# A change to a kernel

A Trainium2 kernel in raw Bass. Each change is traced through the code before it is run; then its result is given, and at the end why.

## The inputs

From the reference program:

~~~python
kernel_name = 'mk_xattn_ffn_d2_seqx_r8_48dc53'
~~~

The reference program's inputs, by name, type and shape:

~~~text
x: float32 [32, 100, 256]
ctx_2048: float32 [32, 1444, 256]
mask_BxSxS2_ff0: float32 [32, 100, 1444]
L0_xattn_Wq: float32 [256, 256]
L0_xattn_bq: float32 [256]
L0_xattn_Wk: float32 [256, 256]
L0_xattn_bk: float32 [256]
L0_xattn_Wv: float32 [256, 256]
L0_xattn_bv: float32 [256]
L0_xattn_Wo: float32 [256, 256]
L0_xattn_bo: float32 [256]
L0_ffn_lut: float32 [16]
L0_ffn_gate_idx: int32 [688, 256]
L0_ffn_up_idx: int32 [688, 256]
L0_ffn_down_idx: int32 [256, 688]
L1_xattn_wq: float32 [256, 256]
L1_xattn_bq: float32 [256]
L1_xattn_wk: float32 [256, 256]
L1_xattn_bk: float32 [256]
L1_xattn_wv: float32 [256, 256]
L1_xattn_bv: float32 [256]
L1_xattn_wo: float32 [256, 256]
L1_xattn_bo: float32 [256]
L1_ffn_Wr: float32 [256, 12]
L1_ffn_br: float32 [12]
L1_ffn_w1: float32 [12, 256, 640]
L1_ffn_b1: float32 [12, 640]
L1_ffn_w2: float32 [12, 640, 256]
L1_ffn_b2: float32 [12, 256]
L1_ffn_Wp1: float32 [256, 128]
L1_ffn_bp1: float32 [128]
L1_ffn_Wp2: float32 [128, 1]
L1_ffn_bp2: float32 [1]
~~~

## The kernel

This version passes the check below. Parts that the changes do not touch are left out, as marked.

~~~python
from contextlib import ExitStack
import numpy as np
import concourse.bass as bass
from concourse import mybir
F32 = mybir.dt.float32
BF16 = mybir.dt.bfloat16
I32 = mybir.dt.int32
ALU = mybir.AluOpType
ACT = mybir.ActivationFunctionType
AX = mybir.AxisListType
B, S, D = 32, 100, 256
T = 1444
KT = -(-T // 128)
TP = KT * 128
LAST = T - (KT - 1) * 128
H, HD = 16, 16
NP = H // 2
INTER, IT = 688, 6
LUT = 16
E, HID, HT = 12, 640, 5
TOPK = 3
EPS_LN, EPS_Q = 1e-5, 1e-8
MAGIC = 1.5 * 2.0 ** 23
G = NP * KT // 2
TERMS = [(k, *p) for k in range(2) for p in ((0, 0), (0, 1), (1, 0))]
SPLITS = {22 + 6 * (i // 2) + 2 * (i % 2): i for i in range(6)}
LAG = 3
VW = 2 * HD + 1
MC = 482
NB1 = B - 1
FIRST = 3
CHUNK = {g: i for i, g in enumerate((0, 3, 5, 8, 10, 13, 16, 19, 22, 25, 28, 31))}
HALF_END = 41
K_IN = 19
M_MAIN = 15
SIDE_UNITS = (26, 38)
def pieces(l, side):
    at = {g: [] for g in range(G)}
    if side:
        for u in range(24):
            at[K_IN + u * (HALF_END - K_IN) // 24].append(u)
        for u in range(24, SIDE_UNITS[l]):
            at[HALF_END + (u - 24) * (G - HALF_END) // max(SIDE_UNITS[l] - 24, 1)].append(u)
    else:
        n = 48 - SIDE_UNITS[l]
        for i in range(n):
            at[i * M_MAIN // n].append(SIDE_UNITS[l] + i)
    return at
FOLD_1, TURN_1 = M_MAIN, 17
FOLD_0, TURN_0 = HALF_END, 42
MASK_AT = (6, 12, 18)
FFN_AT, FFN_DONE = (14, 20, 23), (16, 21, 24)
UNITS = [[pieces(l, side) for side in range(2)] for l in range(2)]
def wait(eng, sem, value):
    if isinstance(value, int) and value <= 0:
        return
    eng.wait_ge(sem, value)
def exists(b):
    return not isinstance(b, int) or 0 <= b < B
def before(layer, b):
    if not isinstance(b, int):
        return (1, b - 2) if layer == 0 else (0, b + 1)
    if layer == 0:
        return (1, b - 2) if b >= 2 else ((0, b - 1) if b == 1 else None)
    return (0, b + 1) if b < NB1 else (1, b - 1)
def count_before(layer, b, per, k):
    p = before(layer, b)
    return (0, 0) if p is None else (p[0], p[1] * per + k + 1)
class Link:
    def __init__(self, eng, sem, per, b):
        self.eng, self.sem, self.per, self.b, self.k = eng, sem, per, b, 0
    def __call__(self, ins):
        self.k += 1
        ins.then_inc(self.sem, 1)
        self.eng.wait_ge(self.sem, self.b * self.per + self.k)
    def end(self):
        assert self.k == self.per, (self.k, self.per)
def build(nc, a, out):
    with ExitStack() as ctx:
        def sem(name):
            return ctx.enter_context(nc.semaphore(name))
        def sems(name):
            return [sem(f"{name}_l{i}") for i in range(2)]
        program(nc, a, out, ctx, sem, sems)
def program(nc, a, out, ctx, sem, sems):
    def sb(stack, name, shape, dt):
        return stack.enter_context(nc.sbuf_tensor(name, shape, dt))
    x2_dram = nc.dram_tensor("x2_dram", (B, S, D), F32, kind="Internal").ap()
    x3_dram = nc.dram_tensor("x3_dram", (B, S, D), F32, kind="Internal").ap()
    ident = sb(ctx, "ident", [128, 128], F32)
    identb = sb(ctx, "identb", [128, 128], BF16)
    half_neg = sb(ctx, "half_neg", [128, 32], F32)
    bank = [ctx.enter_context(nc.psum_tensor(f"bank{i}", [128, 512], F32)) for i in range(8)]
    p1 = ExitStack()
    ctx_t = sb(p1, "ctx_t", [128, 2, TP], F32)
    c_parts = sb(p1, "c_parts", [128, 2, 2, TP], BF16)
    k_parts = sb(p1, "k_parts", [128, 2, 2, TP], BF16)
    khat = [sb(p1, f"khat{i}", [128, NP, TP], BF16) for i in range(2)]
    vhat = [sb(p1, f"vhat{i}", [128, KT, H, VW], BF16) for i in range(2)]
    qhat = [sb(p1, f"qhat{i}", [128, NP, 2, S], BF16) for i in range(2)]
    q_parts = [sb(p1, f"q_parts{i}", [128, 2, 2, S], BF16) for i in range(2)]
    zeros3 = sb(p1, "zeros3", [3, NP, S], BF16)
    probs = sb(p1, "probs", [128, 4, 432], F32)
    rest = sb(p1, "rest", [128, 4, 432], BF16)
    mask_sb = sb(p1, "mask_sb", [S, TP], F32)
    ident2 = sb(p1, "ident2", [S, 2 * S], F32)
    wk = [sb(p1, f"wk{i}", [128, 2, 2, D], BF16) for i in range(2)]
    wv = [sb(p1, f"wv{i}", [128, 2, 2, D], BF16) for i in range(2)]
    mask_chk = sb(p1, "mask_chk", [S, T], F32)
    mask_abs = sb(p1, "mask_abs", [S, 3], F32)
    mask_any = sb(p1, "mask_any", [1, 1], F32)
    mask_flag = sb(p1, "mask_flag", [1, 1], I32)
# ... lines 113 to 166 left out
    X = sb(p2, "X", [S, B, D], F32)
    Y = sb(p2, "Y", [S, B, D], F32)
    acc = sb(p2, "acc", [S, B, D], F32)
    YT = sb(p2, "YT", [128, 2, B * S], F32)
# ... lines 171 to 219 left out
    chk_in, chk_abs, flag_mm, flag_ready = (sem(n) for n in ("chk_in", "chk_abs", "flag_mm", "flag_ready"))
# ... lines 221 to 225 left out
    m_tr = [sems(f"max_tr{h}") for h in range(2)]
    m_split = [sems(f"max_split{h}") for h in range(2)]
    m_rows = [sems(f"max_rows{h}") for h in range(2)]
    m_link = sems("max_link")
# ... lines 230 to 255 left out
    def rows(ap, n):
        return ap.partition_broadcast(n)
    def group(g):
        return g // (KT // 2), 2 * (g % (KT // 2))
# ... lines 260 to 266 left out
    def _(sp):
        def hold(sem, value):
            wait(sp, sem, value)
            if not isinstance(value, int):
                sp.sem_inc(tick, 1)
        n = [0]
        def w(dst, src):
            n[0] += 1
            sp.dma_start(dst, src).then_inc(attn_weights, 16)
# ... lines 276 to 294 left out
        def load_ctx(l, b):
            pl, v = count_before(l, b, 6, 5)
            hold(c_lo[pl], v)
            src = a["ctxT"][b].rearrange("(k p) t -> p k t", p=128)
            sp.dma_start(ctx_t[:, :, 0:T], src).then_inc(ctx_ready[l], 16)
            sp.dma_start(ctx_t[:, :, T:TP], src[:, :, 0:TP - T]).then_inc(ctx_ready[l], 16)
        def load_qhat(l, b):
            hold(dv["q0lo" if l == 0 else "q1lo"], b + 1)
            hold(sc_done[l], b * G)
            if isinstance(b, int) and b == 0:
                sp.wait_ge(const_ready, N_CONST)
            for s in range(2):
# ... lines 307 to 311 left out
        def load_khat(l, b):
            for s in range(2):
                hold(kv_lo[l], b * 12 + 3 * s + 3)
                if s == 0:
                    hold(sc_done[l], b * G)
                    if isinstance(b, int) and b == 0:
                        sp.wait_ge(const_ready, N_CONST)
                        sp.wait_ge(lut_done, 1)
# ... lines 320 to 322 left out
        def load_max(l, b, h):
            hold(m_split[h][l], b + 1)
            hold(m_mm[l], b * 48 + 24 * (h + 1))
            for s in range(2):
                p = 64 * s + 3 * HD
                sp.dma_start(qhat[l][p:p + 3, 4 * h:4 * h + 4, s, :],
                             m_parts[h][12 * s:12 * s + 12, :]).then_inc(m_rows[h][l], 16)
# ... lines 330 to 397 left out
        def expert(n, p):
            sp.dma_start(w1[p][:, :, :], a["w1"][n].rearrange("(k p) o -> p k o", p=128)).then_inc(w_in[p], 16)
            sp.dma_start(w2[p][:, :, :], a["w2"][n].rearrange("(k p) o -> p k o", p=128)).then_inc(w_in[p], 16)
            sp.dma_start(b1[p][:, :], a["b1"][n]).then_inc(w_in[p], 16)
# ... lines 402 to 412 left out
    def _(te):
# ... lines 414 to 427 left out
        def scores(l, b, g, masked):
            j, t = group(g)
            if g >= 2:
                te.wait_ge(exp_done[l], b * G + g - 1)
            else:
                pl, v = count_before(l, b, G, G - 2 + g)
                wait(te, exp_done[pl], v)
            if g == 0:
                te.wait_ge(qhat_ready[l], 16 * 8 * (b + 1))
                te.wait_ge(khat_ready[l], 16 * 6 * (b + 1))
            if g % (G // 2) == 0:
                te.wait_ge(m_rows[g // (G // 2)][l], 16 * 2 * (b + 1))
            for n in range(2):
                o = sc_bank[g % 2][:, n * 2 * S:(n + 1) * 2 * S]
                if masked:
                    te.matmul(o, mask_sb[:, (t + n) * 128:(t + n + 1) * 128], ident2[:, :], start=True, stop=False)
                last = te.matmul(o, khat[l][:, j, (t + n) * 128:(t + n + 1) * 128],
                                 qhat[l][:, j, :, :].rearrange("p s q -> p (s q)"), start=not masked, stop=True)
            last.then_inc(sc_done[l], 1)
        def values(l, b, g):
            j, t = group(g)
            te.wait_ge(res_done[l], b * G + g + 1)
            if g % (KT // 2) == 0:
                if j >= 2:
                    te.wait_ge(o_evac[l], b * NP + j - 1)
                else:
                    pl, v = count_before(l, b, NP, NP - 2 + j)
                    wait(te, o_evac[pl], v)
            pb = probs[:, g % 4, :].bitcast(BF16)
            for s in range(2):
                o = o_bank[j % 2][:, s * VW:(s + 1) * VW]
                for n in range(2):
                    r = LAST if t + n == KT - 1 else 128
                    c = (2 * n + s) * S
                    v = vhat[l][0:r, t + n, s * NP + j, :]
                    te.matmul(o, pb[0:r, 2 * c + 1:2 * c + 256:2], v, start=(t + n == 0 and s == 0),
                              stop=False, skip_group_check=True)
                    last = te.matmul(o, rest[0:r, g % 4, c:c + 128], v, start=False,
                                     stop=(t + n == KT - 1), skip_group_check=True)
            last.then_inc(pv_done[l], 1)
        def chunk(l, b, i, half):
            if half:
                pass
            elif i == 0:
                te.wait_ge(c_lo[l], 6 * (b + 1))
                pl, v = count_before(l, b, 12, 11)
                wait(te, kv_lo[pl], v)
            else:
                te.wait_ge(kv_lo[l], b * 12 + i)
            if i < 6:
                s, c = i // 3, i % 3
                for n, (k, pw, pc) in list(enumerate(TERMS))[3 * half:3 * half + 3]:
                    last = te.matmul(kv_bank[:, :], wk[l][:, pw, k, s * 128:s * 128 + 128],
                                     c_parts[:, pc, k, c * 512:c * 512 + 512], start=(n == 0), stop=(n == 5))
            else:
                t = 2 * (i - 6) + half
                for n, (k, pw, pc) in enumerate(TERMS):
                    last = te.matmul(kv_bank[:, half * D:(half + 1) * D], c_parts[:, pc, k, t * 128:t * 128 + 128],
                                     wv[l][:, pw, k, :], start=(n == 0), stop=(n == 5))
            if half:
                last.then_inc(k_mm[l], 1)
        def maxima(l, b, u, masked):
# ... lines 490 to 507 left out
        def max_turn(l, b, h):
            te.wait_ge(m_fold[h][l], b + 1)
            te.transpose(chb[0:24, 0:S], m_nat[h][:, :, :, :].rearrange("q s k j -> q (s k j)"),
                         identb[0:S, 0:S]).then_inc(m_tr[h][l], 1)
        def turn(src, key, to=None, idn=None):
            for k in range(2):
                last = te.transpose((to or ch)[:, k * S:(k + 1) * S], src[:, k * 128:k * 128 + 128],
                                    (idn or ident)[0:S, 0:S])
            last.then_inc(pe[key], 1)
        def product(xT, wt, key, n=2):
            for k in range(n):
                last = te.matmul(ch[0:S, 0:D], xT[:, k, :], wt[:, k, :], start=(k == 0), stop=(k == n - 1))
            last.then_inc(pe[key], 1)
        def chain_a(b, g):
            post, prep = b - 2, b + 1
            if exists(post):
                if g == 7:
                    te.wait_ge(dv["o1i"], post + 1)
                    turn(q_int, "o1T", chb, identb)
                if g == 9:
                    te.wait_ge(cp["o1T"], post + 1)
                    product(qT, wo1, "wo1")
            if exists(prep):
                if g == 12:
                    te.wait_ge(dv["y0"], prep + 1)
                    turn(y, "q0T")
                if g == 14:
                    te.wait_ge(cp["q0T"], prep + 1)
                    product(yT, wq0, "q0")
                if g == 19:
                    te.wait_ge(dv["q0n"], prep + 1)
                    if exists(b):
                        te.wait_ge(m_split[1][0], b + 1)
                    turn(q_nat, "q0N")
        def chain_b(b, g):
            if not exists(b):
                return
            if g == 6:
                te.wait_ge(o_norm[0], b + 1)
                turn(o_n, "oT")
            if g == 8:
                te.wait_ge(cp["oT"], b + 1)
                product(yT, wo0, "wo")
            if g == 12:
                te.wait_ge(dv["y1"], b + 1)
                turn(y, "y1T")
            if g in FFN_AT:
                f = FFN_AT.index(g)
                if f == 0:
                    te.wait_ge(cp["y1T"], b + 1)
                    if isinstance(b, int) and b == 0:
                        te.wait_ge(lut_done, 1)
                else:
                    te.wait_ge(dv[f"h{f - 1}"], b + 1)
                if f == 1 and exists(b - 1):
                    te.wait_ge(m_split[1][1], b)
                for n in range(2):
                    for m, wt in enumerate((gate_w, up_w)):
                        for k in range(2):
                            last = te.matmul(ch[:, (2 * n + m) * S:(2 * n + m + 1) * S],
                                             wt[:, k, (2 * f + n) * 128:(2 * f + n + 1) * 128], yT[:, k, :],
                                             start=(k == 0), stop=(k == 1))
                last.then_inc(pe[f"ffn{f}"], 1)
            if g == 26:
                te.wait_ge(dv["h2"], b + 1)
                product(hbuf, down_w, "down", IT)
            if g == 31:
                te.wait_ge(dv["q1i"], b + 1)
                turn(q_int, "q1T", chb, identb)
            if g == 33:
                te.wait_ge(cp["q1T"], b + 1)
                product(qT, wq1, "q1")
            if g == 36:
                te.wait_ge(dv["q1n"], b + 1)
                turn(q_nat, "q1N")
            if g == 39:
                te.wait_ge(chk_abs, 3 * b + 3)
                te.wait_ge(dv["q1lo"], b + 1)
                te.matmul(ch[0:1, 0:3], ones_col[0:S, :], mask_abs[:, :], start=True, stop=True).then_inc(flag_mm, 1)
        def slot(prev, main, side, chain, b, masked, bank_read):
            (pl, pb), (ml, mb), (sl, sb_) = prev, main, side
            for g in range(G):
                if exists(mb):
                    scores(ml, mb, g, masked and ml == 1)
                if exists(pb) and g < LAG:
                    values(pl, pb, G - LAG + g)
                if exists(mb) and g >= LAG:
                    values(ml, mb, g - LAG)
                for job, units in ((main, UNITS[ml][0]), (side, UNITS[sl][1])):
                    if exists(job[1]):
                        for u in units[g]:
                            maxima(*job, u, masked and job[0] == 1)
                if exists(mb) and g == TURN_1:
                    key, done = bank_read
                    if exists(done):
                        te.wait_ge(dv[key], done + 1)
                    max_turn(ml, mb, 1)
                if exists(sb_):
                    for half in range(2):
                        if g - half in CHUNK:
                            chunk(sl, sb_, CHUNK[g - half], half)
                    if g == TURN_0:
                        max_turn(sl, sb_, 0)
                chain(b, g)
        def slots(b, masked):
            slot((1, b - 2), (0, b), (1, b - 1), chain_a, b, masked, ("q0n", b + 1))
            slot((0, b), (1, b - 1), (0, b + 1), chain_b, b, masked, ("h0", b))
        def iteration(b):
            if not exists(b - 1):
                slots(b, False)
                return
            te.wait_ge(flag_ready, b)
            te.sem_inc(tick, 1)
            flag = te.value_load(mask_flag[0:1, 0:1], min_val=0, max_val=1)
            with te.If(flag > 0):
                slots(b, True)
            with te.Else():
                slots(b, False)
        for b in range(-1, FIRST):
            iteration(b)
        with te.Fori(FIRST, NB1) as b:
            iteration(b)
        for b in (NB1, B, B + 1):
            iteration(b)
        te.wait_ge(e["y"], 1)
        for b in range(B):
            wait(te, e["yT"], b - 3)
            for k in range(2):
                last = te.transpose(bank[b % 4][:, k * S:(k + 1) * S], Y[:, b, k * 128:k * 128 + 128], ident[0:S, 0:S])
            last.then_inc(e["yT_mm"], 1)
        te.wait_ge(e_in, 16 * N_SMALL)
        te.wait_ge(e["yT"], B)
        for b in range(B):
            for k in range(2):
                last = te.matmul(bank[4][0:S, b * E:(b + 1) * E], YT[:, k, b * S:(b + 1) * S], wr[:, k, :],
                                 start=(k == 0), stop=(k == 1))
        last.then_inc(e["logits"], 1)
        te.wait_ge(e["sums_in"], 1)
        te.matmul(bank[5][0:S, 0:2 * E], onesS[:, :], cms[:, :, :].rearrange("p a e -> p (a e)"),
                  start=True, stop=True).then_inc(e["sums"], 1)
        te.wait_ge(e["gates"], 1)
        for b in range(B):
            if b % 4 == 0:
                wait(te, e["gT"], b // 4 - 1)
            last = te.transpose(bank[b // 4 % 2][0:E, (b % 4) * S:(b % 4 + 1) * S], gt[:, :, b], ident[0:S, 0:S])
            if b % 4 == 3:
                last.then_inc(e["gT_mm"], 1)
        for b in range(B):
            if b % 4 == 0:
                te.wait_ge(e["gT"], b // 4 + 1)
            if b % 2 == 0:
                wait(te, e["init"], b // 2 - 1)
            last = te.matmul(bank[6 + b // 2 % 2][0:S, (b % 2) * D:(b % 2 + 1) * D], gT[:, b, :], b2_s[:, :],
                             start=True, stop=True)
            if b % 2 == 1:
                last.then_inc(e["init_mm"], 1)
        te.wait_ge(e["init"], B // 2)
        def hidden(n, p, tb):
            for i in range(HT):
                m = tb * HT + i
                wait(te, h_done, n * 40 + m - 3)
                for k in range(2):
                    last = te.matmul(bank[m % 4][:, 0:4 * S], w1[p][:, k, i * 128:i * 128 + 128],
                                     YT[:, k, tb * 4 * S:(tb + 1) * 4 * S], start=(k == 0), stop=(k == 1))
                last.then_inc(h_mm, 1)
        def back(n, p, tb):
            te.wait_ge(h_done, n * 40 + tb * HT + HT)
            for q in range(4):
                b = tb * 4 + q
                wait(te, y_acc, n * B + b - 3)
                for i in range(HT):
                    last = te.matmul(bank[4 + q][0:S, 0:D], hid[tb % 2][:, i, q * S:(q + 1) * S], w2[p][:, i, :],
                                     start=(i == 0), stop=(i == HT - 1))
                last.then_inc(y_mm, 1)
        def experts(i):
            for p in range(2):
                n = 2 * i + p
                te.wait_ge(w_in[p], 48 * (i + 1))
                for tb in range(8):
                    hidden(n, p, tb)
                    if tb:
                        back(n, p, tb - 1)
                back(n, p, 7)
# ... lines 691 to 707 left out
    def _(ac):
# ... lines 709 to 712 left out
        def exps(l, b, g):
            ac.wait_ge(sc_done[l], b * G + g + 1)
            if g >= 4:
                ac.wait_ge(pv_done[l], b * G + g - 3)
            else:
                pl, v = count_before(l, b, G, G - 4 + g)
                wait(ac, pv_done[pl], v)
            nc.scalar.activation(probs[:, g % 4, 0:4 * S], sc_bank[g % 2][:, 0:4 * S], ACT.Exp).then_inc(exp_done[l], 1)
        def evac(l, b, j):
            if j == 0:
                wait(ac, o_norm[l], b)
            ac.wait_ge(pv_done[l], b * G + (KT // 2) * (j + 1))
            nc.scalar.activation(o_raw[l][:, j, :, :].rearrange("p s c -> p (s c)"),
                                 o_bank[j % 2][0:S, 0:2 * VW], ACT.Copy).then_inc(o_evac[l], 1)
        def high(l, b, i):
            ac.wait_ge(k_mm[l], b * 12 + i + 1)
            if i < 6:
                s, c = i // 3, i % 3
                if c == 0:
                    pl, v = count_before(l, b, 96, 95)
                    wait(ac, khat_ready[pl], v)
                nc.scalar.activation(k_parts[:, s, 0, c * 512:c * 512 + 512], kv_bank[:, :], ACT.Identity,
                                     bias=bk[l][:, s:s + 1]).then_inc(k_hi[l], 1)
            else:
                t = 2 * (i - 6)
                wait(ac, pv_done[l], b * G)
                nc.scalar.activation(vhat[l][:, t:t + 2, :, 0:HD],
                                     kv_bank[:, :].rearrange("p (n h d) -> p n h d", n=2, h=H),
                                     ACT.Copy).then_inc(k_hi[l], 1)
        def c_high(l, b, i):
            c, k = i // 2, i % 2
            if i == 0:
                ac.wait_ge(ctx_ready[l], 32 * (b + 1))
            if k == 0:
                pl, v = count_before(l, b, 12, 7 + 2 * c)
                wait(ac, k_mm[pl], v)
            nc.scalar.activation(c_parts[:, 0, k, c * 512:c * 512 + 512], ctx_t[:, k, c * 512:c * 512 + 512],
                                 ACT.Copy).then_inc(c_hi[l], 1)
        def copy_T(key, b, dst, src=None):
            ac.wait_ge(pe[key], b + 1)
            nc.scalar.activation(dst[:, :, :].rearrange("p k q -> p (k q)"), (ch if src is None else src)[:, 0:2 * S],
                                 ACT.Copy).then_inc(cp[key], 1)
        def q_high(l, key, b):
            ac.wait_ge(pe[key], b + 1)
            wait(ac, qhat_ready[l], 16 * 8 * b)
            nc.scalar.activation(q_parts[l][:, :, 0, :], ch[:, 0:2 * S].rearrange("p (s q) -> p s q", s=2),
                                 ACT.Copy, scale=1.0 / HD ** 0.5).then_inc(cp[key], 1)
        def chain_a(b, g):
            post, prep = b - 2, b + 1
            if exists(post) and g == 8:
                copy_T("o1T", post, qT, chb)
            if exists(prep):
                if g == 13:
                    copy_T("q0T", prep, yT)
                if g == 20:
                    q_high(0, "q0N", prep)
        def chain_b(b, g):
            if not exists(b):
                return
            if g == 7:
                copy_T("oT", b, yT)
            if g == 13:
                copy_T("y1T", b, yT)
            if g - 1 in FFN_AT:
                f = FFN_AT.index(g - 1)
                ac.wait_ge(pe[f"ffn{f}"], b + 1)
                nc.scalar.activation(ex[:, :, :], ch[:, 0:4 * S].rearrange("p (n m q) -> p n m q", n=2, m=2)[:, :, 0, :],
                                     ACT.Exp, scale=-1.0).then_inc(cp[f"ffn{f}"], 1)
            if g == 32:
                copy_T("q1T", b, qT, chb)
            if g == 37:
                q_high(1, "q1N", b)
        def slot(prev, main, side, chain, b):
            (pl, pb), (ml, mb), (sl, sb_) = prev, main, side
            for g in range(G):
                if exists(sb_) and g - 2 in CHUNK:
                    high(sl, sb_, CHUNK[g - 2])
                if exists(mb):
                    exps(ml, mb, g)
                if exists(pb) and g == LAG:
                    evac(pl, pb, NP - 1)
                if exists(mb) and g >= 9 and (g - 9) % 6 == 0:
                    evac(ml, mb, (g - 9) // 6)
                chain(b, g)
                if exists(mb + 1) and g in SPLITS:
                    c_high(ml, mb + 1, SPLITS[g])
        def slot_a(b):
            slot((1, b - 2), (0, b), (1, b - 1), chain_a, b)
        def slot_b(b):
            slot((0, b), (1, b - 1), (0, b + 1), chain_b, b)
        slot_a(-1)
        slot_b(-1)
        for b in range(FIRST):
            slot_a(b)
            slot_b(b)
        with ac.Fori(FIRST, NB1) as b:
            slot_a(b)
            slot_b(b)
        for b in (NB1, B):
            slot_a(b)
            slot_b(b)
        slot_a(B + 1)
        for b in range(B):
            ac.wait_ge(e["yT_mm"], b + 1)
            nc.scalar.activation(YT[:, :, b * S:(b + 1) * S], bank[b % 4][:, 0:2 * S].rearrange("p (k q) -> p k q", k=2),
                                 ACT.Copy).then_inc(e["yT"], 1)
        ac.wait_ge(e["exp_in"], 1)
        nc.scalar.activation(pr[:, :, :], lg[:, :, :], ACT.Exp).then_inc(e["exp"], 1)
        ac.wait_ge(e["exp_in"], 2)
        nc.scalar.activation(ex3[:, :, :], ew[:, :, :], ACT.Exp).then_inc(e["exp"], 1)
        for c in range(B // 4):
            ac.wait_ge(e["gT_mm"], c + 1)
            nc.scalar.activation(gT[:, 4 * c:4 * c + 4, :].rearrange("e b q -> e (b q)"), bank[c % 2][0:E, 0:4 * S],
                                 ACT.Copy).then_inc(e["gT"], 1)
        for c in range(B // 2):
            ac.wait_ge(e["init_mm"], c + 1)
            nc.scalar.activation(acc[:, 2 * c:2 * c + 2, :].rearrange("q b d -> q (b d)"), bank[6 + c % 2][0:S, :],
                                 ACT.Copy).then_inc(e["init"], 1)
        def experts(i):
            for p in range(2):
                n = 2 * i + p
                ac.wait_ge(w_in[p], 48 * (i + 1))
                for tb in range(8):
                    wait(ac, y_mm, n * B + (tb - 1) * 4)
                    for k in range(HT):
                        m = tb * HT + k
                        ac.wait_ge(h_mm, n * 40 + m + 1)
                        nc.scalar.activation(hid[tb % 2][:, k, :], bank[m % 4][:, 0:4 * S], ACT.Relu,
                                             bias=b1[p][:, k:k + 1]).then_inc(h_done, 1)
        experts(0)
        with ac.Fori(1, E // 2) as i:
            experts(i)
        ac.wait_ge(e["pool_mm"], 1)
        nc.scalar.activation(pooled[:, :, :].rearrange("p k b -> p (k b)"), bank[0][:, 0:2 * B], ACT.Copy,
                             scale=1.0 / S).then_inc(e["pool"], 1)
        ac.wait_ge(e["hp_mm"], 1)
        nc.scalar.activation(hp[:, :], bank[1][:, 0:B], ACT.Relu, bias=bp1[:, 0:1]).then_inc(e["hp"], 1)
        ac.wait_ge(e["z_mm"], 1)
        nc.scalar.activation(fac[:, :], bank[2][0:S, 0:B], ACT.Exp, scale=-1.0, bias=nbp2[:, 0:1]).then_inc(e["z_exp"], 1)
    @block.gpsimd
    def _(po):
        po.memset(ident[:, :], 0.0).then_inc(pool_pro, 1)
        po.memset(identb[:, :], 0.0).then_inc(pool_pro, 1)
        po.wait_ge(pool_pro, 2)
        for m in (ident, identb):
            po.affine_select(out=m[:, :], in_=m[:, :], compare_op=ALU.not_equal, fill=1.0, base=0,
                             pattern=[[-1, 128]], channel_multiplier=1).then_inc(pool_pro, 1)
        po.wait_ge(pool_pro, 4)
        for l in range(2):
            po.memset(vhat[l][:, :, :, VW - 1:VW], 1.0).then_inc(const_ready, 1)
            po.memset(qhat[l][:, :, :, :], 0.0).then_inc(const_ready, 1)
        po.memset(probs[:, :, 4 * S:432], 0.0).then_inc(const_ready, 1)
        po.memset(rest[:, :, 4 * S:432], 0.0).then_inc(const_ready, 1)
        po.memset(mask_sb[:, T:TP], 0.0).then_inc(const_ready, 1)
        po.memset(zeros3[:, :, :], 0.0).then_inc(const_ready, 1)
        po.memset(half_neg[:, :], -0.5).then_inc(const_ready, 1)
        po.wait_ge(w_split, 1)
        po.memset(khat[0][:, :, :], 1.0).then_inc(const_ready, 1)
        def residual(l, b, g):
            po.wait_ge(exp_done[l], b * G + g + 1)
            hi = probs[:, g % 4, :].bitcast(BF16)[:, 1:2 * 4 * S:2]
            po.tensor_tensor(rest[:, g % 4, 0:4 * S], probs[:, g % 4, 0:4 * S], hi, ALU.subtract).then_inc(res_done[l], 1)
        def power(key, b):
            po.wait_ge(ln_var[key], b + 1)
            po.tensor_tensor(rstd[:, :], veps[:, :], half_neg[0:S, 0:1], ALU.pow).then_inc(ln_rstd[key], 1)
        def chain_a(b, g):
            if exists(b + 1) and g == 7:
                power("q0", b + 1)
        def chain_b(b, g):
            if exists(b):
                if g == 10:
                    power("ffn", b)
                if g == 28:
                    power("q1", b)
        def slot(main, chain, b):
            for g in range(G):
                if exists(main[1]):
                    residual(main[0], main[1], g)
                chain(b, g)
        for g in range(G):
            chain_a(-1, g)
        slot((1, -2), chain_b, -1)
        for b in range(FIRST):
            slot((0, b), chain_a, b)
            slot((1, b - 1), chain_b, b)
        with po.Fori(FIRST, NB1) as b:
            slot((0, b), chain_a, b)
            slot((1, b - 1), chain_b, b)
        for b in (NB1, B):
            slot((0, b), chain_a, b)
            slot((1, b - 1), chain_b, b)
        slot((0, B + 1), chain_a, B + 1)
        po.wait_ge(e["var"], 1)
        po.tensor_tensor(rst[:, :], var[:, :], half_neg[0:S, 0:B], ALU.pow).then_inc(e["rstd"], 1)
    @block.vector
    def _(ve):
        k = [0]
        def link(ins):
            k[0] += 1
            ins.then_inc(dve_link, 1)
            ve.wait_ge(dve_link, k[0])
        ve.wait_ge(pool_pro, 4)
        for i in range(2):
            ve.tensor_copy(ident2[:, i * S:(i + 1) * S], ident[0:S, 0:S]).then_inc(const_ready, 1)
        ve.memset(ones_col[:, :], 1.0).then_inc(const_ready, 1)
        ve.wait_ge(attn_weights, 16 * N_DMA)
        for l in range(2):
            for m, dst in enumerate((wk[l], wv[l])):
                link(ve.tensor_copy(dst[:, 0, :, :], w_stage[2 * l + m]))
                last = ve.tensor_tensor(dst[:, 1, :, :], w_stage[2 * l + m], dst[:, 0, :, :], ALU.subtract)
        last.then_inc(w_split, 1)
        link(ve.tensor_reduce(w_amax[:, :].rearrange("p (m k) -> p m k", m=2), w_nat[:, :, :, :], AX.X, ALU.max,
                              apply_absolute_value=True))
        link(ve.tensor_scalar(w_s[:, :], w_amax[:, :], 1.0 / 127.0, EPS_Q, ALU.mult, ALU.max))
        link(ve.reciprocal(w_rs[:, :], w_s[:, :]))
        for r in range(4):
            m, c = r // 2, r % 2
            link(ve.tensor_scalar(w_t[:, m, c, :], w_nat[:, m, c, :], w_rs[:, r:r + 1], MAGIC, ALU.mult, ALU.add))
        wt = w_t.rearrange("p m k c -> p m (k c)")
        link(ve.tensor_scalar(wt, wt, -MAGIC, 127.0, ALU.add, ALU.min))
        link(ve.tensor_scalar(w_int.rearrange("p m k c -> p m (k c)"), wt, -127.0, None, ALU.max))
        ve.tensor_copy(w_sb[:, :, :], w_s[:, :].rearrange("p (r u) -> p r u", u=1).to_broadcast([128, 4, S])).then_inc(wq_int, 1)
        ve.wait_ge(wq_tr, 1)
        for m in range(2):
            last = ve.tensor_copy(sw_r[m][:, :], kv_bank[0:S, m * D:(m + 1) * D])
        last.then_inc(wq_ready, 1)
        link(ve.memset(gate_w[:, :, :], 0.0))
        link(ve.memset(up_w[:, :, :], 0.0))
        link(ve.memset(down_w[:, :, :], 0.0))
        dn = idx_d.rearrange("p j c -> p (j c)").rearrange("p (i o) -> p i o", o=D)
        tm = term.rearrange("p j c -> p (j c)").rearrange("p (i o) -> p i o", o=D)
        full, tail = INTER // 128, INTER % 128
        for idx, tr, dst in ((idx_g[:, :, 0:INTER], term[:, :, 0:INTER], gate_w[:, :, 0:INTER]),
# ... lines 946 to 957 left out
        def reduce_unit(l, b, u):
            hu, c = u // 3, u % 3
            j, s = hu // 2, hu % 2
            h, jj = j // 4, j % 4
            ve.wait_ge(m_mm[l], b * 48 + u + 1)
            ve.tensor_reduce(mx3[:, h, s * 4 + jj, c:c + 1], mx_bank[u % 2][0:S, 0:min(MC, T - c * MC)],
                             AX.X, ALU.max).then_inc(m_red[l], 1)
        def fold(l, b, h):
            ln = Link(ve, m_link[l], 10, b)
            ln.k = 5 * h
            ve.wait_ge(m_red[l], b * 48 + 24 * (h + 1))
            part = [m_nat[h][:, :, k, :] for k in range(3)]
            neg, r1 = (t[:, :].rearrange("q (s j) -> q s j", s=2) for t in (m_neg, m_r1))
            ln(ve.tensor_reduce(mx[:, h, :], mx3[:, h, :, :], AX.X, ALU.max))
            ln(ve.tensor_scalar(m_neg[:, :], mx[:, h, :], -1.0, None, ALU.mult))
            ln(ve.tensor_copy(part[0], neg))
            ln(ve.tensor_tensor(r1, neg, part[0], ALU.subtract))
            ln(ve.tensor_copy(part[1], r1))
            assert ln.k == 5 * h + 5
            ve.tensor_tensor(part[2], r1, part[1], ALU.subtract).then_inc(m_fold[h][l], 1)
        def split(l, b, h):
            ve.wait_ge(m_tr[h][l], b + 1)
            prev = before(l, b)
            if prev is not None:
                wait(ve, m_rows[h][prev[0]], 16 * 2 * (prev[1] + 1))
            ve.tensor_copy(m_parts[h][:, :], chb[0:24, 0:S]).then_inc(m_split[h][l], 1)
        def low(l, b, i):
            ve.wait_ge(k_hi[l], b * 12 + i + 1)
            if i < 6:
                s, c = i // 3, i % 3
                ve.scalar_tensor_tensor(k_parts[:, s, 1, c * 512:c * 512 + 512], kv_bank[:, :], bk[l][:, s:s + 1],
                                        k_parts[:, s, 0, c * 512:c * 512 + 512], ALU.add, ALU.subtract).then_inc(kv_lo[l], 1)
            else:
                t = 2 * (i - 6)
                ve.tensor_tensor(vhat[l][:, t:t + 2, :, HD:2 * HD], kv_bank[:, :].rearrange("p (n h d) -> p n h d", n=2, h=H),
                                 vhat[l][:, t:t + 2, :, 0:HD], ALU.subtract).then_inc(kv_lo[l], 1)
        def c_low(l, b, i):
            c, k = i // 2, i % 2
            ve.wait_ge(c_hi[l], 6 * b + i + 1)
            ve.tensor_tensor(c_parts[:, 1, k, c * 512:c * 512 + 512], ctx_t[:, k, c * 512:c * 512 + 512],
                             c_parts[:, 0, k, c * 512:c * 512 + 512], ALU.subtract).then_inc(c_lo[l], 1)
        def normalise(ln, l, b):
            ve.wait_ge(o_evac[l], (b + 1) * NP)
            ln(ve.reciprocal(rec[:, :, :], o_raw[l][:, :, :, 2 * HD]))
            on = o_n[:, :].rearrange("p (s j d) -> p j s d", s=2, j=NP)
            ln(ve.tensor_tensor(on, o_raw[l][:, :, :, 0:HD], o_raw[l][:, :, :, HD:2 * HD], ALU.add))
            ln(ve.tensor_tensor(on, on, rec[:, :, :].rearrange("p j (s u) -> p j s u", u=1).to_broadcast([S, NP, 2, HD]), ALU.mult))
            ve.tensor_tensor(o_n[:, :], o_n[:, :], bv_r[l][:, :], ALU.add).then_inc(o_norm[l], 1)
        def norm_stats(ln, src, key):
            ln(ve.bn_stats(stats[:, :], src[:, :]))
            ve.sem_inc(tick, 1)
            ln(ve.bn_aggr(mv[:, :], stats[:, :]))
            ve.tensor_scalar(veps[:, :], mv[:, 1:2], EPS_LN, None, ALU.add).then_inc(ln_var[key], 1)
        def norm_apply(src, key, b, done):
            ve.wait_ge(ln_rstd[key], b + 1)
            return ve.tensor_scalar(y[:, :], src[:, :], mv[:, 0:1], rstd[:, 0:1], ALU.subtract, ALU.mult)
        def quantise(ln, src, done):
            ln(ve.tensor_reduce(amax[:, :], src[:, :], AX.X, ALU.max, apply_absolute_value=True))
            ln(ve.tensor_scalar(s_q[:, :], amax[:, :], 1.0 / 127.0, EPS_Q, ALU.mult, ALU.max))
            ln(ve.reciprocal(rs_q[:, :], s_q[:, :]))
            ln(ve.tensor_scalar(t1[:, :], src[:, :], rs_q[:, 0:1], MAGIC, ALU.mult, ALU.add))
            ln(ve.tensor_scalar(t1[:, :], t1[:, :], -MAGIC, 127.0, ALU.add, ALU.min))
            ve.tensor_scalar(q_int[:, :], t1[:, :], -127.0, None, ALU.max).then_inc(done, 1)
        def q_low(l, key, b, done):
            ve.wait_ge(cp[key], b + 1)
            ve.scalar_tensor_tensor(q_parts[l][:, :, 1, :], ch[:, 0:2 * S].rearrange("p (s q) -> p s q", s=2),
                                    1.0 / HD ** 0.5, q_parts[l][:, :, 0, :], ALU.mult, ALU.subtract).then_inc(done, 1)
        state = {}
        def chain_a(b, g):
            post, prep = b - 2, b + 1
            if exists(post):
                if g == 4:
                    state["ln"] = Link(ve, lk["post1"], L_POST1, post)
                    normalise(state["ln"], 1, post)
                    ve.wait_ge(o_norm[1], post + 1)
                    quantise(state["ln"], o_n, dv["o1i"])
                if g == 10:
                    ln = state["ln"]
                    ve.wait_ge(pe["wo1"], post + 1)
                    ln(ve.scalar_tensor_tensor(t1[:, :], ch[0:S, 0:D], s_q[:, 0:1], sw_r[1][:, :], ALU.mult, ALU.mult))
                    ln(ve.tensor_tensor(t1[:, :], t1[:, :], bo_r[1][:, :], ALU.add))
                    ve.wait_ge(x2_in_s, 16 * (post + 1))
                    wait(ve, x3_out, 16 * post)
                    ve.tensor_tensor(x3[:, :], x2_in[:, :], t1[:, :], ALU.add).then_inc(dv["x3"], 1)
                    ln.end()
            if exists(prep):
                if g == 6:
                    state["lnq"] = Link(ve, lk["qprep0"], 2, prep)
                    ve.wait_ge(x_q_in, 16 * (prep + 1))
                    norm_stats(state["lnq"], x_q, "q0")
                    state["lnq"].end()
                if g == 11:
                    norm_apply(x_q, "q0", prep, None).then_inc(dv["y0"], 1)
                if g == 15:
                    ve.wait_ge(pe["q0"], prep + 1)
                    ve.tensor_tensor(q_nat[:, :], ch[0:S, 0:D], bq_r[0][:, :], ALU.add).then_inc(dv["q0n"], 1)
                if g == 21:
                    q_low(0, "q0N", prep, dv["q0lo"])
        def chain_b(b, g):
            if not exists(b):
                return
            if g == 4:
                state["ln"] = Link(ve, lk["post0"], L_POST0, b)
                normalise(state["ln"], 0, b)
            if g == 9:
                ln = state["ln"]
                ve.wait_ge(pe["wo"], b + 1)
                ve.wait_ge(x_res_in, 16 * (b + 1))
                ln(ve.tensor_tensor(t1[:, :], ch[0:S, 0:D], bo_r[0][:, :], ALU.add))
                ve.tensor_tensor(x1[:, :], x_res[:, :], t1[:, :], ALU.add).then_inc(dv["x1"], 1)
                ve.wait_ge(dv["x1"], b + 1)
                norm_stats(ln, x1, "ffn")
            if g == 11:
                norm_apply(x1, "ffn", b, None).then_inc(dv["y1"], 1)
            if g in FFN_DONE:
                f, ln = FFN_DONE.index(g), state["ln"]
                gu = ch[:, 0:4 * S].rearrange("p (n m q) -> p n m q", n=2, m=2)
                ve.wait_ge(cp[f"ffn{f}"], b + 1)
                ln(ve.tensor_scalar(ex1[:, :, :], ex[:, :, :], 1.0, None, ALU.add))
                ln(ve.reciprocal(ex1[:, :, :], ex1[:, :, :]))
                ln(ve.tensor_tensor(hg[:, :, :], gu[:, :, 0, :], ex1[:, :, :], ALU.mult))
                ve.tensor_tensor(hbuf[:, 2 * f:2 * f + 2, :], hg[:, :, :], gu[:, :, 1, :], ALU.mult).then_inc(dv[f"h{f}"], 1)
            if g == 27:
                ln = state["ln"]
                ve.wait_ge(pe["down"], b + 1)
                wait(ve, x2_out, 16 * b)
                ve.tensor_tensor(x2[:, :], x1[:, :], ch[0:S, 0:D], ALU.add).then_inc(dv["x2"], 1)
                ve.wait_ge(dv["x2"], b + 1)
                norm_stats(ln, x2, "q1")
            if g == 29:
                ln = state["ln"]
                ln(norm_apply(x2, "q1", b, None))
                quantise(ln, y, dv["q1i"])
            if g == 34:
                ln = state["ln"]
                ve.wait_ge(pe["q1"], b + 1)
                ln(ve.scalar_tensor_tensor(t1[:, :], ch[0:S, 0:D], s_q[:, 0:1], sw_r[0][:, :], ALU.mult, ALU.mult))
                ve.tensor_tensor(q_nat[:, :], t1[:, :], bq_r[1][:, :], ALU.add).then_inc(dv["q1n"], 1)
            if g in MASK_AT:
                c = MASK_AT.index(g)
                ve.wait_ge(chk_in, 16 * (b + 1))
                ve.tensor_reduce(mask_abs[:, c:c + 1], mask_chk[:, c * MC:min((c + 1) * MC, T)], AX.X, ALU.max,
                                 apply_absolute_value=True).then_inc(chk_abs, 1)
            if g == 40:
                ve.wait_ge(flag_mm, b + 1)
                ln = state["ln"]
                ln(ve.tensor_reduce(mask_any[:, :], ch[0:1, 0:3], AX.X, ALU.max))
                ve.tensor_scalar(mask_flag[:, :], mask_any[:, :], 0.0, None, ALU.is_gt).then_inc(flag_ready, 1)
                ln.end()
            if g == 37:
                q_low(1, "q1N", b, dv["q1lo"])
        L_POST0, L_POST1 = 25, 10
        def slot(main, side, chain, b):
            (ml, mb), (sl, sb_) = main, side
            for g in range(G):
                for job, units in ((main, UNITS[ml][0]), (side, UNITS[sl][1])):
                    if exists(job[1]):
                        for u in units[g]:
                            reduce_unit(*job, u)
                if exists(mb):
                    if g == FOLD_1:
                        fold(ml, mb, 1)
                    if g == TURN_1 + 1:
                        split(ml, mb, 1)
                if exists(sb_):
                    if g == FOLD_0:
                        fold(sl, sb_, 0)
                    if g == TURN_0 + 1:
                        split(sl, sb_, 0)
                    if g - 2 in CHUNK:
                        low(sl, sb_, CHUNK[g - 2])
                chain(b, g)
                if exists(mb + 1) and g - 1 in SPLITS:
                    c_low(ml, mb + 1, SPLITS[g - 1])
        def slot_a(b):
            slot((0, b), (1, b - 1), chain_a, b)
        def slot_b(b):
            slot((1, b - 1), (0, b + 1), chain_b, b)
        slot_a(-1)
        slot_b(-1)
        for b in range(FIRST):
            slot_a(b)
            slot_b(b)
        with ve.Fori(FIRST, NB1) as b:
            slot_a(b)
            slot_b(b)
        for b in (NB1, B):
            slot_a(b)
            slot_b(b)
        slot_a(B + 1)
        def over_last(ap, n):
            names = "abc"[:len(ap.shape) - 1]
            left = " ".join(names)
            return ap.rearrange(f"p {left[:-1]}({left[-1]} u) -> p {left} u", u=1).to_broadcast([*ap.shape, n])
        def over_batches(ap):
            return ap.rearrange("p (u e) -> p u e", u=1).to_broadcast([S, B, E])
        ve.wait_ge(x_in, 16)
        with ve.Fori(0, B) as b:
            ve.bn_stats(st6[:, b, :], X[:, b, :]).then_inc(dve_link, 1)
        k[0] += B
        ve.wait_ge(dve_link, k[0])
        m0, m1 = st6[:, :, 1], st6[:, :, 4]
        link(ve.tensor_tensor(mean[:, :], m0, m1, ALU.add))
        link(ve.tensor_scalar(mean[:, :], mean[:, :], 0.5, None, ALU.mult))
        link(ve.tensor_tensor(dif[:, :], m0, m1, ALU.subtract))
        link(ve.scalar_tensor_tensor(dif[:, :], dif[:, :], 0.25, dif[:, :], ALU.mult, ALU.mult))
        link(ve.tensor_tensor(var[:, :], st6[:, :, 2], st6[:, :, 5], ALU.add))
        link(ve.scalar_tensor_tensor(var[:, :], var[:, :], 1.0 / D, dif[:, :], ALU.mult, ALU.add))
        ve.tensor_scalar(var[:, :], var[:, :], EPS_LN, None, ALU.add).then_inc(e["var"], 1)
        link(ve.tensor_tensor(Y[:, :, :], X[:, :, :], over_last(mean[:, :], D), ALU.subtract))
        ve.wait_ge(e["rstd"], 1)
        ve.tensor_tensor(Y[:, :, :], Y[:, :, :], over_last(rst[:, :], D), ALU.mult).then_inc(e["y"], 1)
        link(ve.memset(onesS[:, :], 1.0))
        for i in range(E):
            link(ve.memset(order[:, i:i + 1], float(E - i)))
        ve.wait_ge(e_in, 16 * N_SMALL)
        link(ve.tensor_scalar(nbp2[:, :], bp2_r[:, :], -1.0, None, ALU.mult))
        ve.tensor_copy(wp2b[:, :], wp2[:, 0:1].to_broadcast([128, S])).then_inc(e["small"], 1)
        ve.wait_ge(e["logits"], 1)
        link(ve.tensor_tensor(lg[:, :, :], bank[4][0:S, 0:B * E].rearrange("p (b e) -> p b e", e=E), over_batches(br_r[:, :]), ALU.add))
        link(ve.tensor_reduce(red[:, :], lg[:, :, :], AX.X, ALU.max))
        ve.tensor_tensor(lg[:, :, :], lg[:, :, :], over_last(red[:, :], E), ALU.subtract).then_inc(e["exp_in"], 1)
        ve.wait_ge(e["exp"], 1)
        link(ve.tensor_reduce(red[:, :], pr[:, :, :], AX.X, ALU.add))
        link(ve.reciprocal(red[:, :], red[:, :]))
        link(ve.tensor_tensor(pr[:, :, :], pr[:, :, :], over_last(red[:, :], E), ALU.mult))
        for r in range(TOPK):
            link(ve.tensor_reduce(top[:, r, :], pr[:, :, :], AX.X, ALU.max))
            link(ve.tensor_tensor(eq[:, :, :], pr[:, :, :], over_last(top[:, r, :], E), ALU.is_equal))
            link(ve.tensor_tensor(eq[:, :, :], eq[:, :, :], over_batches(order[:, :]), ALU.mult))
            link(ve.tensor_reduce(red[:, :], eq[:, :, :], AX.X, ALU.max))
# ... lines 1189 to 1209 left out
        def experts(i):
            for p in range(2):
                n = 2 * i + p
                wait(ve, y_acc, n * B)
                ve.tensor_copy(g_e[p][:, :], gt[:, n, :]).then_inc(ge_ready, 1)
                ve.wait_ge(ge_ready, n + 1)
                for b in range(B):
                    ve.wait_ge(y_mm, n * B + b + 1)
                    ve.scalar_tensor_tensor(acc[:, b, :], bank[4 + b % 4][0:S, 0:D], g_e[p][:, b:b + 1], acc[:, b, :],
                                            ALU.mult, ALU.add).then_inc(y_acc, 1)
# ... lines 1220 to 1232 left out
N_DMA = 21
N_CONST = 13
N_SMALL = 7
def kernel(**inputs):
# ... lines 1237 to 1239 left out
    def heads_last(w):
        return w.reshape(2, NP, HD, *w.shape[1:]).swapaxes(1, 2).reshape(w.shape)
# ... lines 1242 to 1259 left out
    for name, v in host.items():
        v = np.ascontiguousarray(v)
        arrays[f"in_{name}"] = v
        args[name] = nc.dram_tensor(f"in_{name}", v.shape, mybir.dt.from_np(v.dtype), kind="ExternalInput").ap()
    out = nc.dram_tensor("out_0", (B, S, D), F32, kind="ExternalOutput").ap()
# ... lines 1265 to 1268 left out
~~~

## The check

Each version is built for the chip and then run in the instruction-level simulator with its race detector on. The run must end, and the outputs must be finite and agree with the reference within bounds. A version can fail by a data race, a semaphore race, a deadlock, NaN or inf, wrong values, a read of memory that it has not written, or a refusal by the build. The simulator fills memory that was never written with NaN and refuses most reads of bytes that still belong to an earlier tile.

## Change 1, to the kernel above

~~~diff
--- before.py
+++ after.py
@@ -32,8 +32,8 @@
 CHUNK = {g: i for i, g in enumerate((0, 3, 5, 8, 10, 13, 16, 19, 22, 25, 28, 31))}
 HALF_END = 41
 K_IN = 19
-M_MAIN = 15
-SIDE_UNITS = (26, 38)
+M_MAIN = 16
+SIDE_UNITS = (28, 36)
 def pieces(l, side):
     at = {g: [] for g in range(G)}
     if side:
@@ -48,8 +48,8 @@
     return at
 FOLD_1, TURN_1 = M_MAIN, 17
 FOLD_0, TURN_0 = HALF_END, 42
-MASK_AT = (6, 12, 18)
-FFN_AT, FFN_DONE = (14, 20, 23), (16, 21, 24)
+MASK_AT = (24, 30, 38)
+FFN_AT, FFN_DONE = (14, 20, 26), (16, 21, 27)
 UNITS = [[pieces(l, side) for side in range(2)] for l in range(2)]
 def wait(eng, sem, value):
     if isinstance(value, int) and value <= 0:
@@ -568,27 +568,31 @@
                                              wt[:, k, (2 * f + n) * 128:(2 * f + n + 1) * 128], yT[:, k, :],
                                              start=(k == 0), stop=(k == 1))
                 last.then_inc(pe[f"ffn{f}"], 1)
-            if g == 26:
+            if g == 29:
                 te.wait_ge(dv["h2"], b + 1)
                 product(hbuf, down_w, "down", IT)
-            if g == 31:
+            if g == 34:
                 te.wait_ge(dv["q1i"], b + 1)
                 turn(q_int, "q1T", chb, identb)
-            if g == 33:
+            if g == 36:
                 te.wait_ge(cp["q1T"], b + 1)
                 product(qT, wq1, "q1")
-            if g == 36:
+            if g == 39:
                 te.wait_ge(dv["q1n"], b + 1)
                 turn(q_nat, "q1N")
-            if g == 39:
+            if g == 45:
                 te.wait_ge(chk_abs, 3 * b + 3)
                 te.wait_ge(dv["q1lo"], b + 1)
+                if exists(b + 1):
+                    te.wait_ge(m_split[0][0], b + 2)
                 te.matmul(ch[0:1, 0:3], ones_col[0:S, :], mask_abs[:, :], start=True, stop=True).then_inc(flag_mm, 1)
         def slot(prev, main, side, chain, b, masked, bank_read):
             (pl, pb), (ml, mb), (sl, sb_) = prev, main, side
             for g in range(G):
                 if exists(mb):
                     scores(ml, mb, g, masked and ml == 1)
+                if exists(sb_) and g - 1 in CHUNK:
+                    chunk(sl, sb_, CHUNK[g - 1], 1)
                 if exists(pb) and g < LAG:
                     values(pl, pb, G - LAG + g)
                 if exists(mb) and g >= LAG:
@@ -603,9 +607,8 @@
                         te.wait_ge(dv[key], done + 1)
                     max_turn(ml, mb, 1)
                 if exists(sb_):
-                    for half in range(2):
-                        if g - half in CHUNK:
-                            chunk(sl, sb_, CHUNK[g - half], half)
+                    if g in CHUNK:
+                        chunk(sl, sb_, CHUNK[g], 0)
                     if g == TURN_0:
                         max_turn(sl, sb_, 0)
                 chain(b, g)
@@ -778,17 +781,17 @@
                 ac.wait_ge(pe[f"ffn{f}"], b + 1)
                 nc.scalar.activation(ex[:, :, :], ch[:, 0:4 * S].rearrange("p (n m q) -> p n m q", n=2, m=2)[:, :, 0, :],
                                      ACT.Exp, scale=-1.0).then_inc(cp[f"ffn{f}"], 1)
-            if g == 32:
+            if g == 35:
                 copy_T("q1T", b, qT, chb)
-            if g == 37:
+            if g == 40:
                 q_high(1, "q1N", b)
         def slot(prev, main, side, chain, b):
             (pl, pb), (ml, mb), (sl, sb_) = prev, main, side
             for g in range(G):
-                if exists(sb_) and g - 2 in CHUNK:
-                    high(sl, sb_, CHUNK[g - 2])
                 if exists(mb):
                     exps(ml, mb, g)
+                if exists(sb_) and g - 1 in CHUNK:
+                    high(sl, sb_, CHUNK[g - 1])
                 if exists(pb) and g == LAG:
                     evac(pl, pb, NP - 1)
                 if exists(mb) and g >= 9 and (g - 9) % 6 == 0:
@@ -882,7 +885,7 @@
             if exists(b):
                 if g == 10:
                     power("ffn", b)
-                if g == 28:
+                if g == 31:
                     power("q1", b)
         def slot(main, chain, b):
             for g in range(G):
@@ -1077,18 +1080,18 @@
                 ln(ve.reciprocal(ex1[:, :, :], ex1[:, :, :]))
                 ln(ve.tensor_tensor(hg[:, :, :], gu[:, :, 0, :], ex1[:, :, :], ALU.mult))
                 ve.tensor_tensor(hbuf[:, 2 * f:2 * f + 2, :], hg[:, :, :], gu[:, :, 1, :], ALU.mult).then_inc(dv[f"h{f}"], 1)
-            if g == 27:
+            if g == 30:
                 ln = state["ln"]
                 ve.wait_ge(pe["down"], b + 1)
                 wait(ve, x2_out, 16 * b)
                 ve.tensor_tensor(x2[:, :], x1[:, :], ch[0:S, 0:D], ALU.add).then_inc(dv["x2"], 1)
                 ve.wait_ge(dv["x2"], b + 1)
                 norm_stats(ln, x2, "q1")
-            if g == 29:
+            if g == 32:
                 ln = state["ln"]
                 ln(norm_apply(x2, "q1", b, None))
                 quantise(ln, y, dv["q1i"])
-            if g == 34:
+            if g == 37:
                 ln = state["ln"]
                 ve.wait_ge(pe["q1"], b + 1)
                 ln(ve.scalar_tensor_tensor(t1[:, :], ch[0:S, 0:D], s_q[:, 0:1], sw_r[0][:, :], ALU.mult, ALU.mult))
@@ -1098,18 +1101,20 @@
                 ve.wait_ge(chk_in, 16 * (b + 1))
                 ve.tensor_reduce(mask_abs[:, c:c + 1], mask_chk[:, c * MC:min((c + 1) * MC, T)], AX.X, ALU.max,
                                  apply_absolute_value=True).then_inc(chk_abs, 1)
-            if g == 40:
+            if g == 46:
                 ve.wait_ge(flag_mm, b + 1)
                 ln = state["ln"]
                 ln(ve.tensor_reduce(mask_any[:, :], ch[0:1, 0:3], AX.X, ALU.max))
                 ve.tensor_scalar(mask_flag[:, :], mask_any[:, :], 0.0, None, ALU.is_gt).then_inc(flag_ready, 1)
                 ln.end()
-            if g == 37:
+            if g == 40:
                 q_low(1, "q1N", b, dv["q1lo"])
         L_POST0, L_POST1 = 25, 10
         def slot(main, side, chain, b):
             (ml, mb), (sl, sb_) = main, side
             for g in range(G):
+                if exists(sb_) and g - 2 in CHUNK:
+                    low(sl, sb_, CHUNK[g - 2])
                 for job, units in ((main, UNITS[ml][0]), (side, UNITS[sl][1])):
                     if exists(job[1]):
                         for u in units[g]:
@@ -1124,8 +1129,6 @@
                         fold(sl, sb_, 0)
                     if g == TURN_0 + 1:
                         split(sl, sb_, 0)
-                    if g - 2 in CHUNK:
-                        low(sl, sb_, CHUNK[g - 2])
                 chain(b, g)
                 if exists(mb + 1) and g - 1 in SPLITS:
                     c_low(ml, mb + 1, SPLITS[g - 1])
~~~

### Trace

1. Hunks in order.
 - Constants: `M_MAIN` 15→16, `SIDE_UNITS` (26, 38)→(28, 36). These move maxima units and `FOLD_1`.
 - `MASK_AT` becomes (24, 30, 38), and the third FFN piece moves to 26/27.
 - Tensor chain_b: down 29, q1T 34, q1 36, q1N 39, flag matmul 45 with a new wait on `m_split[0][0]`. All of these use the `ch`/`chb` bank.
 - Tensor slot: the second half of a chunk goes right after `scores`, the first half stays after maxima (`kv_bank`, `k_mm`).
 - Scalar: q1T copy 35, `q_high` 40, `high` at g-1 after `exps`.
 - Pool: `power("q1")` at 31.
 - Vector: x2 30, norm and quantise 32, q1n 37, flag 46, `q_low` 40, `low` first in the group.

2. Unit lists. G = 8*12/2 = 48.
 - Layer 0 side: u 0..23 at `19 + u*22//24`, the last at 19+21 = 40. Then u 24..27 at 41 + {0,1,3,5} = 41, 42, 44, 46.
 - Layer 1 side: 24..35 at 41 + (u-24)*7//12, the last at 41+6 = 47.
 - Main: layer 0 has 20 units at i*16//20, layer 1 has 12 at i*16//12, both ending at g = 15.
 - Each unit 0..47 occurs once and in order: layer 0 goes 0..27 in slot b, then 28..47 in the next slot a; layer 1 goes 0..35 in slot a, then 36..47 in slot b.
 - Do main and side units interleave on `mx_bank[u % 2]`? Main ends at 15 and side starts at `K_IN` = 19, so parity still alternates.
 - The waits inside `maxima` are left out.

3. `fold(ml, mb, 1)` is now at g = 16. It needs `m_red` at b*48+48, and the last main unit is at 15. `mx3[:, 1]` is next written by side units u >= 24 at g >= 41, on the same engine. `max_turn` at 17 waits `m_fold[1]`, and `split` follows at 18. In slot b the turn also waits `dv["h0"] >= b+1`, raised by vector at g = 16 after the fold; that comes from scalar 15 and tensor 14, both earlier groups. No cycle there.

4. Flag matmul against `max_turn` in the same bank. The old order was flag 39/40, turn 42; the new one is turn 42, split 43, flag 45/46.
 - Can the flag matmul overwrite `chb[0:24, 0:S]` before `split` reads it? `te.wait_ge(m_split[0][0], b + 2)`: side is (0, b+1), and its split is increment number b+2 of that semaphore. For b = 0 it waits for 2, given by splits of batches 0 and 1. For b = 30 it waits for 32, from batch 31. For b = 31, `exists(32)` is false and `max_turn` is skipped too. Inside the loop the value is an expression of b. Closed by that wait, and only vector increments it.

5. The reverse: can `max_turn` at 42 overwrite q1N while it is still being read? The old flag chain used to stand between them. q1N is written at 39, `q_high` reads at 40 and raises `cp`, `q_low` waits `cp` and reads at 40. `fold(…, 0)` is on vector at 41, behind `q_low`. The Trainium skill's PSUM page states that VectorE queues are strict FIFO and that engine-attached updates fire on completion; `m_fold[0]` comes from the fold's last op, after five linked waits. `te.wait_ge(m_fold[h][l], b + 1)` therefore covers both readers.

6. After the flag at 46, who uses `ch` next? In slot a: g = 7 `turn(q_int, "o1T")` waits `dv["o1i"]`, raised at vector group 4 of that slot, behind the flag reduce and its link wait. Where post does not exist (b = 1), g = 12 waits `dv["y0"]`, vector group 11, also later. Tensor additionally waits `flag_ready` before the next iteration. `mask_flag` is rewritten only after `flag_mm` b+1, which tensor issues after that iteration's `value_load`.

7. chain_b dependencies at the new places.
 - ffn2: tensor 26 waits `h1` (vector 21); scalar 27 (`g - 1 in FFN_AT`); vector 27; down 29 waits `h2`; vector 30; pool 31; vector 32.
 - q1T 34 / scalar 35 / q1 36 / vector 37 / q1N 39 / scalar and vector 40.
 - Each wait's producer is in an earlier group, or in the same group on an engine not waiting back. Pool 31 needs `exp_done` of group 31, from tensor scores 31, issued before tensor blocks at 34.
 - Link count: 3 + 1 + 2 + 9 + 2 + 6 + 1 + 1 = 25 = `L_POST0`, and the flag at 46 is still the last link, with `ln.end()` there.

8. Mask reductions at 24, 30, 38; `chk_abs` reaches 3b+3 before the flag matmul at 45. `mask_abs` of b+1 is overwritten at group 24 of the next slot b, after vector waited `flag_mm` b+1. The reload of `mask_chk` is left out: whether the DMA queue holds it ahead of a load needed in groups 18 to 38 cannot be read from the printed lines, so no fault is drawn from it.

9. Chunks. Half 0 at g, half 1 at g+1, `high` at g+1, `low` at g+2; the smallest gap is 2 (3 to 5, 8 to 10).
 - Trip i = 2 at g = 5: tensor waits `kv_lo` b*12+2. `low` for i = 1 is vector's first item at group 5, waiting `k_hi` from scalar group 4. That needs `k_mm`, raised at tensor group 4 right after `scores`. Could tensor's maxima at 5 block on reductions behind `low`? `low` depends only on groups already issued, so it proceeds. No cycle.
 - i = 0: `c_lo` and the previous `kv_lo` 12, half 1 at g = 1. Last: g = 31, half 1 at 32, `high` 32, `low` 33.
 - `high` at g+1 follows `exps(g+1)`, which needs `scores(g+1)`, before half 1 on tensor, and `pv_done` b*G+g-2, from `values` of an earlier group. It closes.

10. Accumulation: for i < 6, `start=(n == 0)` falls in half 0 and n = 3..5 add in half 1; the scores in between use other banks as named. For i >= 6 half 1 starts on columns D:2D, clearing bits of a finished group, not its data. No `kv_bank` write precedes `kv_lo`, so no reader collides.

11. `c_high` at 22..36 needs `k_mm` 8, 10, 12, raised at groups 20, 26, 32; the uses at 22, 28, 34 come later. `c_parts` is safe.

12. Weighing: no printed line gives a fault. The riskiest access is the flag matmul on `ch` after the turn at 42; `te.wait_ge(m_split[0][0], b + 2)` closes it, and `m_fold` closes the opposite direction. The remaining doubt is the unprinted DMA order around `mask_chk`, which could only give a hang. The forecast is a pass.

Verdict before the run: it passes the check (chance of passing: 77 in 100).

### Result

The version passed the check.

## Why change 1 passed

A near version failed with a data race:

~~~text
PsumBankConflict: PSUM bank conflict (core 0): DVE READ(bank7) and the earlier PE WRITE(bank7) both use PSUM bank 7, partitions 0-31, and nothing orders them: the earlier instruction is PE instruction #841 and engine DVE is only synchronized with PE instructions through #839.
Prior Instruction I-1884 :  PE Matmult wait:S[dv_q1lo]>=1 out=[dt.float32@bank7_set:[[512, 1], [1, 3]]] in=[dt.float32@mask_abs_set:[[3, 100], [1, 3]], dt.float32@ones_col_set:[[1, 100], [1, 1]]] start_tensor_calc=True stop_tensor_calc=True tile_size=(128, 32) tile_position=(0, 0)  update:S[flag_mm]++1
[cut]
~~~

From that version to this one:

~~~diff
--- before.py
+++ after.py
@@ -584,4 +584,6 @@
                 te.wait_ge(chk_abs, 3 * b + 3)
                 te.wait_ge(dv["q1lo"], b + 1)
+                if exists(b + 1):
+                    te.wait_ge(m_split[0][0], b + 2)
                 te.matmul(ch[0:1, 0:3], ones_col[0:S, :], mask_abs[:, :], start=True, stop=True).then_inc(flag_mm, 1)
         def slot(prev, main, side, chain, b, masked, bank_read):
~~~

The most fragile place is the bank shared by `ch` and `chb`. The change moves the flag matmul from before `max_turn(sl, sb_, 0)` to after it. At group 42 tensor transposes into `chb[0:24, 0:S]`. At 43 vector's `split` copies that region out. At 45 tensor writes `ch[0:1, 0:3]`. `te.wait_ge(chk_abs, 3 * b + 3)` and `te.wait_ge(dv["q1lo"], b + 1)` are met by vector work in groups 38 and 40, before the split, so they do not hold the write back. `te.wait_ge(m_split[0][0], b + 2)` does: for b = 0 the second increment is batch 1's split.

The near version lacks only that wait. Its message names the write: the PE Matmult with `wait:S[dv_q1lo]>=1`, reading `mask_abs` and updating `flag_mm`, in bank 7, partitions 0-31. The DVE read is not printed in full; it is likely the `tensor_copy` in `split`, which of tensor's semaphores waits only `m_tr`. The reduce at 46 waits `flag_mm`.

The deciding rule is in the message and in the Trainium skill's PSUM page: two engines on one bank and quadrant must be ordered. In the old kernel the flag matmul and its reduce, at 39 and 40, came before the turn at 42, and `fold` stood behind that reduce on vector's queue.

The trace in hindsight. Step 4 decided it: it found the flag matmul moved behind the turn and closed it with the `m_split[0][0]` wait, whose absence is the near version's race. Step 5 closed the opposite direction through `m_fold`.

Step 2 is false in "both ending at g = 15": layer 0 ends at 19*16//20 = 15, but layer 1's last main unit is at 11*16//12 = 14. The fold at 16 stays behind both, so nothing follows from it.

The link sum of 25, the `k_mm` counts 8, 10, 12 and the batch-30 wait of 32 recount correctly.

Step 8 rested on left-out lines for the `mask_chk` reload, and step 2 left open the waits in `maxima`. The pass settles both for the simulated run; a chip was not run.

To carry over. When a matmul is moved past another writer of the same PSUM bank, check that its waits cover the other writer's last reader, not just the producers of its own operands.
